# A change to a kernel

A Trainium2 kernel in raw Bass. Each change is traced through the code before it is run; then its result is given, and at the end why.

## The inputs

From the reference program:

~~~python
kernel_name = 'mk_conv_preact_d2_conv_nhwc256_r4_504b0c'
~~~

The reference program's inputs, by name, type and shape:

~~~text
x: float32 [32, 32, 32, 64]
L0_conv_q: float32 [2, 16]
L0_conv_Wk: float32 [64, 32]
L0_conv_Wv: float32 [64, 32]
L0_conv_Wmlp: float32 [32, 4]
L0_conv_alpha: float32 []
L0_conv_We: float32 [4, 3, 3, 64, 64]
L0_conv_be: float32 [4, 64]
L1_conv_Wr: float32 [64, 16]
L1_conv_br: float32 [16]
L1_conv_gamma: float32 [16]
L1_conv_beta: float32 [16]
L1_conv_mean: float32 [16]
L1_conv_var: float32 [16]
L1_conv_Ws: float32 [16, 144]
L1_conv_bs: float32 [144]
L1_conv_Wi: float32 [64, 64]
L1_conv_bi: float32 [64]
~~~

## The kernel

This version passes the check below. Parts that the changes do not touch are left out, as marked.

~~~python
from contextlib import ExitStack
import numpy as np
import concourse.bass as bass
from concourse import mybir
F32 = mybir.dt.float32
F32R = mybir.dt.float32r
BF16 = mybir.dt.bfloat16
ALU = mybir.AluOpType
ACT = mybir.ActivationFunctionType
AX = mybir.AxisListType
B, H, W, C = 32, 32, 32, 64
S = H * W
NP = B // 2
GP = NP // 2
HW = S // 2
PW = W + 2
PS = PW * PW
K = 4
HEADS, DH = 2, 16
D = HEADS * DH
STEPS = 3
PHASES = 2 * STEPS
TEMP = 1.5
TAPS = 9
CR = 16
G16 = 16
GN_EPS = 1e-5
BN_EPS = 1e-3
PARTS = 3
AR = PARTS * 4 * GP
RR = 98
T = S // 128
CH = 4
PROLOGUE_USES = (
    [("turn", k) for k in range(CH)] + [("gn", 0)] + [("turn", k) for k in range(CH, GP)] + [("gn", 1), ("scores",)]
    + [("spread", i, n) for i in range(CH) for n in range(2)] + [("gn", 2)]
    + [("spread", i, n) for i in range(CH, GP) for n in range(2)]
    + [("logits",), ("map", 0), ("gn", 3)]
)
POOLS = (0, 2, 3, 3, 3, 3, 2, 0)
POOL_TAPS = {0: (), 2: (3, 7), 3: (3, 8, 13)}
LOGITS_SLOT = 6
assert sum(POOLS) == GP * HEADS
def slot_uses(j, last=False):
    if last:
        return [(("map", j + 1), 0)] if j < GP - 1 else [(("gn", 4), 2 * TAPS - 1)]
    uses = [(("map", (j + 1) % GP), 0)]
    if j == 0:
        uses += [(("scores",), 6)]
    first = sum(POOLS[:j])
    uses += [(("spread", (first + m) // HEADS, (first + m) % HEADS), POOL_TAPS[POOLS[j]][m]) for m in range(POOLS[j])]
    if j == LOGITS_SLOT:
        uses += [(("logits",), 12)]
    return uses
PHASE_USES = [key for j in range(GP) for key, _ in slot_uses(j)]
LAST_USES = [key for j in range(GP) for key, _ in slot_uses(j, True)]
assert len(PHASE_USES) % 2 == 0
RESIDUAL = [k for j in range(GP) for k in ([j] if j < 2 else [j, GP + j - 2])] + [NP - 2, NP - 1]
class Use:
    def __init__(self, p, key):
        if isinstance(p, int) and p == -1:
            at = PROLOGUE_USES.index(key)
            self.unit, self.before, self.full = at % 2, at // 2, at + 1
        elif isinstance(p, int) and p == PHASES - 1:
            at = len(PROLOGUE_USES) + p * len(PHASE_USES) + LAST_USES.index(key)
            self.unit, self.before, self.full = at % 2, at // 2, at + 1
        else:
            at = len(PROLOGUE_USES) + PHASE_USES.index(key)
            self.unit = at % 2
            self.before = p * (len(PHASE_USES) // 2) + at // 2
            self.full = p * len(PHASE_USES) + at + 1
        self.freed = self.before + 1
class Steps:
    def __init__(self, eng, sem):
        self.eng, self.sem, self.base, self.n = eng, sem, 0, 0
    def start(self, base):
        self.base, self.n = base, 0
    def then(self, instruction):
        self.n += 1
        instruction.then_inc(self.sem, 1)
        self.eng.wait_ge(self.sem, self.base + self.n)
BF16_ONE = 0x3F80
SOFT_STEPS, ROUTE_STEPS = 7, 23
POW_STEP = 3
DIRECT = 4
LO_DVE = (1, 3, 6)
LO_POOL = tuple(t for t in range(TAPS) if t != DIRECT and t not in LO_DVE)
SPLIT = tuple(t for t in range(TAPS) if t != DIRECT)
PRODS = 6
RING = 4
R_AFTER = 5
LAG = 4
assert 2 * TAPS % PRODS == 0 and len(SPLIT) % RING == 0
def build(nc, A, out):
    ctx = ExitStack()
    with ctx:
        def sb(name, shape, dt=F32):
            return ctx.enter_context(nc.sbuf_tensor(name, shape, dt))
        def sem(name):
            return ctx.enter_context(nc.semaphore(name))
        xin = sb("xin", [128, NP, S])
        x = sb("x", [128, NP, S])
        with ExitStack() as routed_only:
            experts = routed_only.enter_context(nc.sbuf_tensor("experts", [128, K, TAPS * C], F32))
            work = routed_only.enter_context(nc.sbuf_tensor("work", [128, S], F32))
            parts = routed_only.enter_context(nc.sbuf_tensor("parts", [AR, 2, S], BF16))
# ... lines 107 to 162 left out
        conv = ctx.enter_context(nc.psum_tensor("conv", [128, 2, S], F32))
        att = ctx.enter_context(nc.psum_tensor("att", [128, 2, S], F32))
# ... lines 165 to 183 left out
        nmr_ready = sem("nmr_ready")
        x_ready = sem("x_ready")
        soft_step = sem("soft_step")
        negmax_ready = sem("negmax_ready")
# ... lines 188 to 228 left out
        def pad_flat(t, n):
            return t[:, n, :, :].rearrange("p a b -> p (a b)")[:, 0:S]
# ... lines 231 to 233 left out
        def prod_slot(s, kk):
            return (s * TAPS + kk) % PRODS
        def img(ap):
            return ap.rearrange("p (a b) -> p a b", a=H)
        def inner(padded, p, s):
            return padded[p, s, 1:H + 1, 1:W + 1]
# ... lines 240 to 242 left out
        def halves():
            return ((h, slice(h * HW, (h + 1) * HW)) for h in range(2))
        CONSTS = [
# ... lines 246 to 260 left out
        LATE_CONSTS = [(st_sum, A["c_sum"]), (st_ws[AR:RR, :], A["bs"].partition_broadcast(2))]
        LATE_CONSTS += [(st_ws[CR * a:CR * a + CR, :], A["Ws"]) for a in range(2 * PARTS)]
        BLOCKS = [(wi[64 * n:64 * n + 64, 64 * n:64 * n + 64], A["Wi"]) for n in range(2)]
        BLOCKS += [(wr[64 * n:64 * n + 64, 32 * a + CR * n:32 * a + CR * n + CR], A["Wr"])
                   for n in range(2) for a in range(PARTS)]
        CONSTS_IN = 16 * (len(CONSTS) + len(BLOCKS))
        ZEROS = 3
        block = ctx.enter_context(nc.Block())
        @block.sync
        def _(eng):
            def load_pair(k, n):
                for m in range(2):
                    eng.dma_start(xpix[n][:, :, 64 * m:64 * m + 64],
                                  A["x"][2 * k + m, :, :].rearrange("(p t) c -> p t c", t=T)).then_inc(pix_in[n], 16)
# ... lines 275 to 281 left out
            for n in range(GP):
                eng.wait_ge(att_full, Use(-1, ("turn", n)).full)
                load_pair(GP + n, n)
            eng.wait_ge(x1_step, RESIDUAL.index(2) + 1)
            for dst, src in LATE_CONSTS:
                eng.dma_start(dst, src).then_inc(late_consts_in, 16)
            def store_pair(k, n, uses):
                eng.wait_ge(misc_free, uses)
                for m in range(2):
                    eng.dma_start(out[2 * k + m, :, :].rearrange("(p t) c -> p t c", t=T),
                                  pix[n][:, :, 64 * m:64 * m + 64]).then_inc(stored[n], 16)
            with eng.Fori(0, GP - 1) as i:
                for n in range(2):
                    store_pair(2 * i + n, n, 6 * i + 3 * n + 8)
            for n in range(2):
                store_pair(NP - 2 + n, n, 3 * NP + n)
            for n in range(2):
                eng.wait_ge(stored[n], 2 * 16 * GP)
        @block.tensor
        def _(eng):
            def claim(use):
                if not (isinstance(use.before, int) and use.before == 0):
                    eng.wait_ge(att_free[use.unit], use.before)
            def turn(k):
                if k < GP:
                    use = Use(-1, ("turn", k))
                    claim(use)
                    unit, full = att[:, use.unit, :], att_full
                else:
                    unit, full = conv[:, k % 2, :], second_turned
                    if k >= GP + 2:
                        eng.wait_ge(second_emptied, k - GP - 1)
                eng.wait_ge(pix_in[k % GP], 32 * (k // GP + 1))
                for t in range(T):
                    last = nc.tensor.transpose(unit[:, 128 * t:128 * t + 128], xpix[k % GP][:, t, :], ident[:, :])
                last.then_inc(full, 1)
            def group_average(p, c, lo_k, hi_k, value):
                use = Use(p, ("gn", c))
                claim(use)
                eng.wait_ge(mv_ready, value)
                nc.tensor.matmul(att[:, use.unit, 0:2 * (hi_k - lo_k)], pair_avg[:, :], mv[:, lo_k:hi_k, :],
                                 start=True, stop=True).then_inc(att_full, 1)
            def scores(p, a, g):
                use = Use(p, ("scores",))
                claim(use)
                prologue = isinstance(a, int) and a == 0
                if not prologue:
                    eng.wait_ge(x_ready, NP + 2 * GP * p)
                for i in range(GP):
                    if prologue:
                        eng.wait_ge(x_ready, i + 1)
                    for h, cols in halves():
                        last = nc.tensor.matmul(att[0:AR, use.unit, cols], wq8[:, AR * i:AR * i + AR],
                                                x[:, g * GP + i, cols], start=(i == 0), stop=(i == GP - 1))
                last.then_inc(att_full, 1)
            def spread(p, a, g, i, n):
                use = Use(p, ("spread", i, n))
                claim(use)
                if i == 0 and n == 0:
                    eng.wait_ge(parts_ready, a + 1)
                for h, cols in halves():
                    last = nc.tensor.matmul(att[:, use.unit, cols], spread_sel[:, 3 * i + n, :], parts[:, g, cols],
                                            start=True, stop=True)
                last.then_inc(att_full, 1)
            def attention_map(p, g, i):
                use = Use(p, ("map", i))
                claim(use)
                for h, cols in halves():
                    last = nc.tensor.matmul(att[:, use.unit, cols], spread_sel[:, 3 * i + 2, :], parts[:, g, cols],
                                            start=True, stop=True)
                last.then_inc(att_full, 1)
            def logits(p, a):
                use = Use(p, ("logits",))
                claim(use)
                eng.wait_ge(gated_ready, a + 1)
                nc.tensor.matmul(att[:, use.unit, 0:GP * K], same_image[:, :],
                                 zt[:, 0, :, :], start=True, stop=True).then_inc(att_full, 1)
            def convolve(p, j, a, g, final=False):
                q = p * GP + j
                s = j % 2
                for at in range(2 * TAPS):
                    n, t = divmod(at, TAPS)
                    kh, kw = divmod(t, 3)
                    if t == 0:
                        eng.wait_ge(xlo_ready, 2 * q + 1 + n)
                        eng.wait_ge(wlo_ready, 2 * q + 1 + n)
                        eng.wait_ge(x_ready, NP + 2 * q - 1 + n)
                    for h, cols in halves():
                        last = nc.tensor.matmul(
                            conv[:, n, cols], ws[n][:, s, t, :],
                            xs[n][:, s, kh + 16 * h:kh + 16 * h + 16, kw:kw + W],
                            start=(t == 0), stop=(t == TAPS - 1))
                    if t == TAPS - 1:
                        last.then_inc(conv_full, 1)
                    for key, behind in slot_uses(j, final):
                        if behind == at:
                            if key[0] == "map":
                                attention_map(p, a[1] if key[1] == 0 else g, key[1])
                            elif key[0] == "gn":
                                group_average(p, 4, 0, GP, NP + RESIDUAL.index(GP - 1) + 1)
                            elif key[0] == "scores":
                                scores(p, a[0], a[1])
                            elif key[0] == "spread":
                                spread(p, a[0], a[1], key[1], key[2])
                            elif key[0] == "logits":
                                logits(p, a[0])
            eng.wait_ge(turn_consts_in, 32)
            for key in PROLOGUE_USES:
                if key[0] == "turn":
                    turn(key[1])
                elif key[0] == "gn":
                    group_average(-1, key[1], CH * key[1], CH * key[1] + CH, CH * key[1] + CH)
                elif key[0] == "scores":
                    eng.wait_ge(setup_done, 1)
                    scores(-1, 0, 0)
                elif key[0] == "spread":
                    spread(-1, 0, 0, key[1], key[2])
                    if key[2] == 1:
                        turn(GP + key[1])
                elif key[0] == "logits":
                    logits(-1, 0)
                else:
                    attention_map(-1, 0, 0)
            eng.wait_ge(second_emptied, GP)
            with eng.Fori(0, PHASES - 1) as p:
                g = eng.snap(p % 2)
                ng = eng.snap((p + 1) % 2)
                for j in range(GP):
                    convolve(p, j, (p + 1, ng), g)
            for j in range(GP):
                convolve(PHASES - 1, j, None, (PHASES - 1) % 2, final=True)
            def project(k, s, m, weights, rows):
                if not (isinstance(m, int) and m == 0):
                    eng.wait_ge(misc_free, m)
                eng.wait_ge(xn_ready, k + 1)
                for h, cols in halves():
                    last = nc.tensor.matmul(att[0:rows, 1, cols], weights, xn[s][:, cols], start=True, stop=True)
                last.then_inc(misc_full, 1)
            def turn_back(k, m):
                eng.wait_ge(misc_free, m)
                eng.wait_ge(fin_ready, k + 1)
                cols = fin.rearrange("c (p t) -> c t p", t=T)
                for t in range(T):
                    last = nc.tensor.transpose(att[:, 1, 128 * t:128 * t + 128], cols[:, t, :], ident[:, :])
                last.then_inc(misc_full, 1)
            def expand(k, s, kk):
                e = k * TAPS + kk
                unit = (s * TAPS + kk) % 2
                if kk == 0:
                    eng.wait_ge(rstk_ready, k + 1)
                if not (isinstance(k, int) and k == 0 and kk < 2):
                    eng.wait_ge(prod_ready, e - 1)
                for h, cols in halves():
                    last = nc.tensor.matmul(conv[:, unit, cols], wse[:, kk, :], rstk[s][0:RR, cols],
                                            start=True, stop=True)
                last.then_inc(exp_full, 1)
            def add_up(k, s, kk):
                if kk == 0 and not (isinstance(k, int) and k == 0):
                    eng.wait_ge(fin_ready, k)
                if kk == DIRECT:
                    eng.wait_ge(prod_ready, k * TAPS + kk + 1)
                    passes = [(sum_sel[:, kk, :].bitcast(F32), prod[prod_slot(s, kk)])]
                else:
                    if kk in LO_DVE:
                        eng.wait_ge(lo_dve_ready, k * len(LO_DVE) + LO_DVE.index(kk) + 1)
                    else:
                        eng.wait_ge(lo_pool_ready, k * len(LO_POOL) + LO_POOL.index(kk) + 1)
                    slot = SPLIT.index(kk) % RING
                    passes = [(sum_sel[:, kk, :], hi[slot]), (sum_sel[:, kk, :], lo[slot])]
                for n, (sel, src) in enumerate(passes):
# ... lines 452 to 455 left out
            def involve(k, s, first=False, last=False):
                for kk in range(TAPS):
                    expand(k, s, kk)
                    if kk >= LAG:
                        add_up(k, s, kk - LAG)
                    elif not first:
                        add_up(k - 1, 1 - s, TAPS + kk - LAG)
                    m = 2 if first else 3 * k + 2
                    if kk == LAG - 1 and not last:
                        project(k + 1, 1 - s, m, wi[:, :], 128)
                    if kk == LAG + 1 and not last:
                        project(k + 1, 1 - s, m + 1, wr[:, :], AR)
                    if kk == LAG + 3 and not first:
                        turn_back(k - 1, m if last else m + 2)
            eng.wait_ge(wse_ready, 1)
            project(0, 0, 0, wi[:, :], 128)
# ... lines 472 to 485 left out
        def _(eng):
            eng.dma_start(ident[:, :], A["c_ident"]).then_inc(turn_consts_in, 16)
            eng.dma_start(pair_avg[:, :], A["c_pair"]).then_inc(turn_consts_in, 16)
            def softplus():
                eng.wait_ge(setup, 2)
                nc.scalar.activation(sp[:, 1:2], sp[:, 0:1], ACT.Exp, scale=-1.0).then_inc(setup_act, 1)
                eng.wait_ge(setup_act, 1)
                nc.scalar.activation(sp[:, 2:3], sp[:, 1:2], ACT.Ln, bias=one[:, 0:1]).then_inc(setup_act, 1)
            def turned(k):
                if k < GP:
                    use = Use(-1, ("turn", k))
                    eng.wait_ge(att_full, use.full)
                    unit, freed = att[:, use.unit, :], att_free[use.unit]
                else:
                    eng.wait_ge(second_turned, k - GP + 1)
                    unit, freed = conv[:, k % 2, :], second_emptied
                nc.scalar.activation(xin[:, k, :].rearrange("c (p t) -> c p t", t=T),
                                     unit.rearrange("c (t p) -> c p t", t=T), ACT.Copy).then_inc(freed, 1)
            def normalise(c):
                eng.wait_ge(nmr_ready, c + 1)
                for k in range(c * CH, (c + 1) * CH):
                    nc.scalar.activation(x[:, k, :], xin[:, k, :], ACT.Identity, bias=nmr[:, k:k + 1],
                                         scale=rstd[:, k:k + 1]).then_inc(x_ready, 1)
            def exponentials(p, a):
                use = Use(p, ("scores",))
                eng.wait_ge(negmax_ready, a + 1)
                nc.scalar.activation(attn, att[0:AR, use.unit, :], ACT.Exp, bias=soft[:, 1:2],
                                     accum_out=soft[:, 2:3]).then_inc(att_free[use.unit], 1)
            def route_exp(a):
                eng.wait_ge(shifted_ready, a + 1)
                nc.scalar.activation(rt[:, 3, :, :], rt[:, 2, :, :], ACT.Exp, scale=1.0 / TEMP).then_inc(rexp_ready, 1)
            def factor(p, use, q):
                eng.wait_ge(att_full, use.full)
                if not (isinstance(q, int) and q == 0):
                    eng.wait_ge(xlo_ready, 2 * q)
                nc.scalar.activation(xm[:, :], att[:, use.unit, :], ACT.Identity, bias=one[:, 0:1],
                                     scale=gain[:, 0:1]).then_inc(att_free[use.unit], 1)
            def weights_hi(q, s, n):
                if n == 0:
                    eng.wait_ge(comb_step, K * (q + 1))
                for p in (other[n], own[n]):
                    nc.scalar.activation(ws[n][p, s, :, own[n]], comb[own[n], :, :], ACT.Copy).then_inc(whi_ready, 1)
            def x_hi(q, s, n):
                if n == 0:
                    eng.wait_ge(xm_ready, q + 1)
                nc.scalar.activation(inner(xs[n], own[n], s), img(xm[own[n], :]), ACT.Copy).then_inc(xhi_ready, 1)
            def empty_conv(q, n, row, a):
                eng.wait_ge(conv_full, 2 * q + n + 1)
                if n == 0:
                    eng.wait_ge(bias_ready, a + 1)
                nc.scalar.activation(main[other[n], :], conv[own[n], n, :], ACT.Identity,
                                     bias=bias[own[n], bass.ds(row, 1)]).then_inc(main_ready, 1)
            def phase(p, g, attend):
                for j in range(GP):
                    q = p * GP + j
                    s = (j + 1) % 2
                    ahead = j < GP - 1 or attend
                    row = g * GP + j
                    if ahead:
                        factor(p, Use(p, ("map", (j + 1) % GP)), q + 1)
                        if j == GP - 1:
                            empty_conv(q, 0, row, p)
                        weights_hi(q + 1, s, 0)
                        x_hi(q + 1, s, 0)
                    if j > 0 and not (ahead and j == GP - 1):
                        empty_conv(q, 0, row, p)
                    if ahead:
                        weights_hi(q + 1, s, 1)
                        x_hi(q + 1, s, 1)
                    if j == 0:
                        empty_conv(q, 0, row, p)
                    if attend and j == 0:
                        exponentials(p, p + 1)
                    if attend and j == LOGITS_SLOT:
                        route_exp(p + 1)
                    empty_conv(q, 1, row, p)
            for k in range(CH):
                turned(k)
            normalise(0)
            for k in range(CH, GP):
                turned(k)
            softplus()
            normalise(1)
            exponentials(-1, 0)
            for k in range(GP, GP + CH):
                turned(k)
            normalise(2)
            for k in range(GP + CH, NP):
                turned(k)
            route_exp(0)
            eng.wait_ge(setup_done, 1)
            eng.wait_ge(pads_in, 4)
            factor(-1, Use(-1, ("map", 0)), 0)
            for n in range(2):
                weights_hi(0, 0, n)
                x_hi(0, 0, n)
            normalise(3)
            with eng.Fori(0, PHASES - 1) as p:
                g = eng.snap(p % 2)
                phase(p, g, True)
            phase(PHASES - 1, (PHASES - 1) % 2, False)
            eng.wait_ge(nmr_ready, 5)
            eng.wait_ge(pads_zeroed, 4)
            def normalise2(k, s):
                nc.scalar.activation(xn[s], xin[:, k, :], ACT.Identity, bias=nmr[:, bass.ds(k, 1)],
                                     scale=rstd[:, bass.ds(k, 1)]).then_inc(xn_ready, 1)
            def empty_xi(s, m):
                eng.wait_ge(misc_full, m + 1)
                nc.scalar.activation(xip[s][:, 1:H + 1, 1:W + 1], img(att[:, 1, :]), ACT.Identity, bias=bi_s[:, 0:1])\
                    .then_inc(misc_free, 1)
            def empty_r(k, s, m):
                eng.wait_ge(misc_full, m + 1)
                if not (isinstance(k, int) and k == 0):
                    eng.wait_ge(rstk_ready, k)
                nc.scalar.activation(r96, att[0:AR, 1, :], ACT.Relu, bias=rsc[:, 3:4], scale=rsc[:, 1:2])\
                    .then_inc(misc_free, 1)
                eng.wait_ge(misc_free, m + 1)
                nc.scalar.activation(rstk[s][0:AR, :], r96, ACT.Copy).then_inc(rhi_ready, 1)
            def split_prod(k, s, kk, first):
                n = SPLIT.index(kk)
                eng.wait_ge(prod_ready, k * TAPS + kk + 1)
                if not (first and n < RING):
                    eng.wait_ge(sum_done, (k if n >= RING else k - 1) * TAPS + SPLIT[n - RING] + 1)
                nc.scalar.activation(hi[n % RING], prod[prod_slot(s, kk)], ACT.Copy).then_inc(hi_ready, 1)
            def empty_pix(k, s, m):
                eng.wait_ge(misc_full, m + 1)
                if not (isinstance(k, int) and k < 2):
                    eng.wait_ge(stored[s], (k - s) * 16)
                nc.scalar.activation(pix[s], att[:, 1, :].rearrange("p (t c) -> p t c", t=T), ACT.Copy)\
                    .then_inc(misc_free, 1)
            def involve(k, s, first=False, last=False):
                m = 2 if first else 3 * k + 2
                if not last:
                    normalise2(k + 1, 1 - s)
                for kk in range(TAPS):
                    if kk != DIRECT:
                        split_prod(k, s, kk, first)
                    if kk == 4 and not last:
                        empty_xi(1 - s, m)
                    if kk == 6 and not last:
                        empty_r(k + 1, 1 - s, m + 1)
                    if kk == 8 and not first:
                        empty_pix(k - 1, 1 - s, m if last else m + 2)
            normalise2(0, 0)
            empty_xi(0, 0)
# ... lines 631 to 641 left out
        def _(eng):
# ... lines 643 to 646 left out
            eng.wait_ge(zeroed, ZEROS)
            gn = Steps(eng, gn_step)
            def group_norm(src, lo_k, hi_k, full, freed):
                n = hi_k - lo_k
                avg = src.rearrange("p (k s) -> p k s", s=2)
                rows = mv[:, lo_k:hi_k, :]
                eng.wait_ge(full[0], full[1])
                gn.then(v.tensor_scalar(negmean[:, lo_k:hi_k], avg[:, :, 0], -1.0, None, ALU.mult))
                v.tensor_scalar(gnt[:, 1, 0:n], avg[:, :, 1], GN_EPS, None, ALU.add).then_inc(freed[0], 1)
                eng.wait_ge(freed[0], freed[1])
                gn.then(v.tensor_tensor(gnt[:, 2, 0:n], rows[:, :, 0], negmean[:, lo_k:hi_k], ALU.add))
                gn.then(v.tensor_tensor(gnt[:, 3, 0:n], gnt[:, 2, 0:n], gnt[:, 2, 0:n], ALU.mult))
                v.tensor_tensor(variance[:, lo_k:hi_k], gnt[:, 3, 0:n], gnt[:, 1, 0:n], ALU.add)\
                    .then_inc(variance_ready, 1)
            so = Steps(eng, soft_step)
            def row_max(p, a):
                use = Use(p, ("scores",))
                so.start(SOFT_STEPS * a)
                eng.wait_ge(att_full, use.full)
                so.then(v.tensor_reduce(soft[:, 0:1], att[0:AR, use.unit, :], AX.X, ALU.max))
                v.tensor_scalar(soft[:, 1:2], soft[:, 0:1], -1.0, None, ALU.mult).then_inc(negmax_ready, 1)
            def softmax(p, a, g):
                use = Use(p, ("scores",))
                eng.wait_ge(att_free[use.unit], use.freed)
                so.then(v.reciprocal(soft[:, 3:4], soft[:, 2:3]))
                so.then(v.tensor_scalar(attn, attn, soft[:, 3:4], None, ALU.mult))
                so.then(v.tensor_copy(parts[:, g, :], attn))
                so.then(v.tensor_tensor(attn, attn, parts[:, g, :], ALU.subtract))
                so.then(v.tensor_copy(parts[32:64, g, :], attn[32:64, :]))
                so.then(v.tensor_copy(parts[64:AR, g, :], attn[64:AR, :]))
                assert so.n == SOFT_STEPS
                v.tensor_tensor(parts[64:AR, g, :], attn[64:AR, :], parts[64:AR, g, :], ALU.subtract)\
                    .then_inc(parts_ready, 1)
            def pool(p, a, g, i, n):
                use = Use(p, ("spread", i, n))
                if i == 0 and n == 0:
                    eng.wait_ge(parts_ready, a + 1)
                else:
                    before = Use(p, ("spread", i - 1 + n, 1 - n))
                    eng.wait_ge(att_free[before.unit], before.freed)
                eng.wait_ge(att_full, use.full)
                v.scalar_tensor_tensor(work[:, :], att[:, use.unit, :], 1.0, x[:, g * GP + i, :], ALU.mult, ALU.mult,
                                       accum_out=pooled[:, i, n:n + 1]).then_inc(att_free[use.unit], 1)
            def bc(ap, axis, shape):
                return ap.unsqueeze(axis).to_broadcast(shape)
            def route(p, a, g):
                sh = [128, GP, K]
                r = Steps(eng, route_step)
                r.start(ROUTE_STEPS * a)
                for n in range(HEADS):
                    use = Use(p, ("spread", GP - 1, n))
                    eng.wait_ge(att_free[use.unit], use.freed)
                for n in range(HEADS):
                    r.then(v.tensor_tensor(zt[:, n, :, :], bc(pooled[:, :, n], 2, sh), bc(gate[:, n, :], 1, sh), ALU.mult))
                v.tensor_tensor(zt[:, 0, :, :], zt[:, 0, :, :], zt[:, 1, :, :], ALU.add).then_inc(gated_ready, 1)
                use = Use(p, ("logits",))
                eng.wait_ge(att_full, use.full)
                ok = allowed[:, g, :, :]
                v.tensor_tensor(rt[:, 0, :, :], att[:, use.unit, 0:GP * K].rearrange("p (i k) -> p i k", k=K), ok,
                                ALU.mult).then_inc(att_free[use.unit], 1)
                eng.wait_ge(att_free[use.unit], use.freed)
                r.then(v.tensor_scalar(rt[:, 1, :, :], ok, -1.0, 1e9, ALU.add, ALU.mult))
                r.then(v.tensor_tensor(rt[:, 0, :, :], rt[:, 0, :, :], rt[:, 1, :, :], ALU.add))
                r.then(v.tensor_reduce(rs[:, 0, :], rt[:, 0, :, :], AX.X, ALU.max))
                v.tensor_tensor(rt[:, 2, :, :], rt[:, 0, :, :], bc(rs[:, 0, :], 2, sh), ALU.subtract)\
                    .then_inc(shifted_ready, 1)
                eng.wait_ge(rexp_ready, a + 1)
                r.then(v.tensor_reduce(rs[:, 1, :], rt[:, 3, :, :], AX.X, ALU.add))
                r.then(v.reciprocal(rs[:, 2, :], rs[:, 1, :]))
                w = rt[:, 4, :, :]
                r.then(v.tensor_tensor(w, rt[:, 3, :, :], bc(rs[:, 2, :], 2, sh), ALU.mult))
                full = [128, GP, K, K]
                wj, we = bc(w, 2, full), bc(w, 3, full)
                r.then(v.tensor_tensor(cmp[:, 0, :, :, :], wj, we, ALU.is_gt))
                r.then(v.tensor_tensor(cmp[:, 1, :, :, :], wj, we, ALU.is_equal))
                r.then(v.tensor_tensor(cmp[:, 2, :, :, :], cmp[:, 1, :, :, :], bc(earlier[:, :, :], 1, full), ALU.mult))
                r.then(v.tensor_tensor(cmp[:, 1, :, :, :], cmp[:, 2, :, :, :], cmp[:, 0, :, :, :], ALU.add))
                r.then(v.tensor_reduce(rt[:, 5, :, :], cmp[:, 1, :, :, :], AX.X, ALU.add))
                r.then(v.tensor_scalar(rt[:, 6, :, :], rt[:, 5, :, :], 1.5, None, ALU.is_lt))
                r.then(v.tensor_tensor(rt[:, 7, :, :], w, rt[:, 6, :, :], ALU.mult))
                r.then(v.tensor_reduce(rs[:, 3, :], rt[:, 7, :, :], AX.X, ALU.add))
                r.then(v.tensor_scalar(rs[:, 4, :], rs[:, 3, :], 1e-9, None, ALU.add))
                r.then(v.reciprocal(rs[:, 5, :], rs[:, 4, :]))
                r.then(v.tensor_tensor(wsel[:, :, :], rt[:, 7, :, :], bc(rs[:, 5, :], 2, sh), ALU.mult))
                r.then(v.tensor_scalar(rt[:, 8, :, :], rt[:, 5, :, :], 0.5, None, ALU.is_lt))
                some = allowed[:, g, :, 0:K - 1]
                r.then(v.tensor_tensor(rt[:, 9, :, 0:K - 1], some, rt[:, 8, :, 0:K - 1], ALU.subtract))
                r.then(v.tensor_scalar(some, rt[:, 9, :, 0:K - 1], 0.0, 1.0, ALU.max, ALU.min))
                r.then(v.tensor_tensor(rt[:, 10, :, :], wsel[:, :, :], bc(be_s[:, :], 1, sh), ALU.mult))
                assert r.n == ROUTE_STEPS
                v.tensor_reduce(bias[:, bass.ds(g * GP, GP)] if not isinstance(g, int) else bias[:, g * GP:(g + 1) * GP],
                                rt[:, 10, :, :], AX.X, ALU.add).then_inc(bias_ready, 1)
            def modulate(p, g, i, q):
                use = Use(p, ("map", i))
                eng.wait_ge(att_free[use.unit], use.freed)
                v.tensor_tensor(xm[:, :], xm[:, :], x[:, g * GP + i, :], ALU.mult).then_inc(xm_ready, 1)
            def combine(i, q):
                if not (isinstance(q, int) and q == 0):
                    eng.wait_ge(wlo_ready, 2 * q)
                cflat = comb[:, :, :].rearrange("p a b -> p (a b)")
                v.tensor_scalar(cflat, experts[:, 0, :], wsel[:, i, 0:1], None, ALU.mult).then_inc(comb_step, 1)
                for e in range(1, K):
                    eng.wait_ge(comb_step, K * q + e)
                    v.scalar_tensor_tensor(cflat, experts[:, e, :], wsel[:, i, e:e + 1], cflat, ALU.mult, ALU.add)\
                        .then_inc(comb_step, 1)
            def add_lo(q, n, row):
                eng.wait_ge(main_ready, 2 * q + n + 1)
                v.tensor_tensor(x[own[n], row, :], main[other[n], :], conv[other[n], n, :], ALU.add)\
                    .then_inc(x_ready, 1)
            def channel_stats(k):
                for n in range(2):
                    gn.then(v.bn_stats(stats[:, k, n, :], xin[:, k, n * HW:(n + 1) * HW]))
                v.bn_aggr(mv[:, k, :], stats[:, k, :, :]).then_inc(mv_ready, 1)
            def turned_stats(k):
                if k < GP:
                    use = Use(-1, ("turn", k))
                    eng.wait_ge(att_free[use.unit], use.freed)
                else:
                    eng.wait_ge(second_emptied, k - GP + 1)
                channel_stats(k)
            def chunk_norm(c):
                use = Use(-1, ("gn", c))
                group_norm(att[:, use.unit, 0:2 * CH], CH * c, CH * c + CH, (att_full, use.full),
                           (att_free[use.unit], use.freed))
            def residual(n):
                k = RESIDUAL[n]
                eng.wait_ge(x_ready, NP + 2 * GP * (PHASES - 1) + (2 * (k - GP + 1) if k >= GP else 0))
                v.tensor_tensor(xin[:, k, :], xin[:, k, :], x[:, k, :], ALU.add).then_inc(x1_step, 1)
                eng.wait_ge(x1_step, n + 1)
                channel_stats(k)
            def constants_ready():
# ... lines 778 to 788 left out
                        p = slice(64 * n, 64 * n + 64)
                        dst = wq8[p, :].rearrange("p (i r) -> p i r", r=AR + 4)[:, :, 32 * part + 2 * n:32 * part + 2 * n + 2]
                        st.then(v.tensor_scalar(dst, wq[p, :].unsqueeze(1).to_broadcast([64, GP, HEADS]),
                                                DH ** -0.5, None, ALU.mult))
                st.then(v.tensor_tensor(
                    tmp32[:, :, :, :],
                    wv_s[:, :].rearrange("p (n d) -> p n d", n=HEADS).unsqueeze(2).to_broadcast([128, HEADS, K, DH]),
                    wm_s[:, :].rearrange("p (n d k) -> p n k d", n=HEADS, d=DH), ALU.mult))
                st.then(v.tensor_reduce(gate[:, :, :], tmp32[:, :, :, :], AX.X, ALU.add))
                eng.wait_ge(setup_pool, 2)
                st.then(v.tensor_tensor(rsc[:, 1:2], rsc[:, 2:3], rpar[:, 1:2], ALU.mult))
                st.then(v.tensor_tensor(rsc[:, 2:3], rpar[:, 0:1], rpar[:, 3:4], ALU.subtract))
                st.then(v.scalar_tensor_tensor(rsc[:, 3:4], rsc[:, 2:3], rsc[:, 1:2], rpar[:, 2:3], ALU.mult, ALU.add))
                eng.wait_ge(setup_act, 2)
                st.then(v.tensor_scalar(sp[:, 3:4], alpha[:, :], 0.0, sp[:, 2:3], ALU.max, ALU.add))
                st.then(v.tensor_scalar(gain[:, :], sp[:, 3:4], float(S) / HEADS, None, ALU.mult))
                v.memset(allowed[:, :, :, :], 1.0).then_inc(setup_done, 1)
            gn.start(0)
            for c in range(2):
                for k in range(CH * c, CH * c + CH):
                    turned_stats(k)
                chunk_norm(c)
            constants_ready()
            row_max(-1, 0)
            softmax(-1, 0, 0)
            for i in range(GP):
                for n in range(HEADS):
                    pool(-1, 0, 0, i, n)
                turned_stats(GP + i)
                if i == CH - 1:
                    chunk_norm(2)
            route(-1, 0, 0)
            combine(0, 0)
            modulate(-1, 0, 0, 0)
            chunk_norm(3)
            combine(1, 1)
            def phase(p, g, ng, attend):
                for j in range(GP):
                    q = p * GP + j
                    row = g * GP + j
                    if j < GP - 1:
                        modulate(p, g, j + 1, q + 1)
                    elif attend:
                        combine(0, q + 1)
                        modulate(p, ng, 0, q + 1)
                    pools = [key for key, _ in slot_uses(j) if attend and key[0] == "spread"]
                    early = 2 if j == LOGITS_SLOT else 1
                    for key in pools[:early]:
                        pool(p, p + 1, ng, key[1], key[2])
                    if attend and j == 0:
                        row_max(p, p + 1)
                    add_lo(q, 0, row)
                    if attend and j == 0:
                        softmax(p, p + 1, ng)
                    for key in pools[early:]:
                        pool(p, p + 1, ng, key[1], key[2])
                    if attend and j == LOGITS_SLOT:
                        route(p, p + 1, ng)
                    if not attend:
                        residual(RESIDUAL.index(j))
                        if j >= 2:
                            residual(RESIDUAL.index(j) + 1)
                    if j < GP - 2:
                        combine(j + 2, q + 2)
                    elif attend and j == GP - 1:
                        combine(1, q + 2)
                    add_lo(q, 1, row)
            with eng.Fori(0, PHASES - 1) as p:
                g = eng.snap(p % 2)
                ng = eng.snap((p + 1) % 2)
                phase(p, g, ng, True)
            phase(PHASES - 1, (PHASES - 1) % 2, None, False)
            late = Steps(eng, late_setup)
            eng.wait_ge(late_consts_in, 16 * len(LATE_CONSTS))
            late.then(v.tensor_copy(sum_sel[:, :, :].rearrange("p a b -> p (a b)"), st_sum))
            late.then(v.tensor_copy(
                st_exp.rearrange("p (g j t) -> p g j t", g=G16, j=C // G16),
                st_ws.rearrange("p (g t) -> p g t", g=G16).unsqueeze(2).to_broadcast([RR, G16, C // G16, TAPS])))
            for n in range(2):
                late.then(v.tensor_scalar(st_bd[:, :, 64 * n:64 * n + 64], st_exp.rearrange("p (t c) -> p t c", t=TAPS),
                                        masks[:, n:n + 1], None, ALU.mult))
            hi_of = wse[:, :, :].rearrange("p a b -> p (a b)")
            bd = st_bd.rearrange("p t c -> p (t c)")
            late.then(v.tensor_copy(hi_of, bd))
            late.then(v.tensor_tensor(bd, bd, hi_of.bitcast(F32), ALU.subtract))
            late.then(v.tensor_scalar(bd, bd, masks[:, 2:3], None, ALU.mult))
            v.scalar_tensor_tensor(hi_of, hi_of.bitcast(F32), masks[:, 3:4], bd, ALU.mult, ALU.add).then_inc(wse_ready, 1)
            use = Use(PHASES - 1, ("gn", 4))
            group_norm(att[:, use.unit, 0:2 * GP], 0, GP, (att_full, use.full), (att_free[use.unit], use.freed))
            for n in range(2):
                v.memset(xip[n], 0.0).then_inc(pads_zeroed, 1)
                v.memset(rstk[n][AR:RR, :].bitcast(F32), 1.0).then_inc(pads_zeroed, 1)
            residual(NP - 2)
            residual(NP - 1)
            def product(k, s, kk, first, second):
                e = k * TAPS + kk
                unit = (s * TAPS + kk) % 2
                kh, kw = divmod(kk, 3)
                eng.wait_ge(exp_full, e + 1)
                if kk == 0:
                    eng.wait_ge(misc_free, 1 if first else 3 if second else 3 * k)
                old = (kk - PRODS) % TAPS
                before = k if kk >= PRODS else k - 1
                if not (first and kk < PRODS):
                    if old == DIRECT:
                        eng.wait_ge(sum_done, before * TAPS + old + 1)
                    elif old in LO_POOL:
                        eng.wait_ge(lo_pool_ready, before * len(LO_POOL) + LO_POOL.index(old) + 1)
                    else:
                        eng.wait_ge(lo_dve_ready, before * len(LO_DVE) + LO_DVE.index(old) + 1)
                v.tensor_tensor(img(prod[prod_slot(s, kk)]), img(conv[:, unit, :]), xip[s][:, kh:kh + H, kw:kw + W], ALU.mult)\
                    .then_inc(prod_ready, 1)
            def split_lo(k, s, kk):
                slot = SPLIT.index(kk) % RING
                eng.wait_ge(hi_ready, k * len(SPLIT) + SPLIT.index(kk) + 1)
                v.tensor_tensor(lo[slot], prod[prod_slot(s, kk)], hi[slot].bitcast(F32), ALU.subtract).then_inc(lo_dve_ready, 1)
            def finish(k, m):
                eng.wait_ge(sum_done, TAPS * (k + 1))
                if m is not None:
                    eng.wait_ge(misc_full, m)
                v.tensor_tensor(fin, att[:, 0, :], xin[:, k, :], ALU.add).then_inc(fin_ready, 1)
            def involve(k, s, first=False, second=False):
                for kk in range(TAPS):
                    product(k, s, kk, first, second)
                    if kk - 2 in LO_DVE:
                        split_lo(k, s, kk - 2)
                    if kk == LAG - 1 and not first:
                        finish(k - 1, None if second else 3 * k + 2)
            involve(0, 0, first=True)
            group_norm(att[:, 1, 0:2 * GP], GP, NP, (misc_full, 5), (misc_free, 5))
# ... lines 919 to 926 left out
        def _(eng):
# ... lines 928 to 933 left out
            def inverse_root(c, lo_k, hi_k):
                n = hi_k - lo_k
                eng.wait_ge(variance_ready, c + 1)
                v.tensor_tensor(rstd[:, lo_k:hi_k], variance[:, lo_k:hi_k], mhalf[:, 0:n], ALU.pow)\
                    .then_inc(inverse_ready, 1)
                eng.wait_ge(inverse_ready, c + 1)
                v.tensor_tensor(nmr[:, lo_k:hi_k], negmean[:, lo_k:hi_k], rstd[:, lo_k:hi_k], ALU.mult)\
                    .then_inc(nmr_ready, 1)
            def split_lo(q, s):
                if isinstance(q, int) and q == 0:
                    eng.wait_ge(nmr_ready, 3)
                else:
                    eng.wait_ge(xlo_ready, 2 * q)
                for n in range(2):
# ... lines 948 to 973 left out
            def r_lo(k, s):
                if isinstance(k, int) and k == 0:
                    eng.wait_ge(nmr_ready, 5)
                else:
                    eng.wait_ge(lo_pool_ready, (k - 1) * len(LO_POOL) + LO_POOL.index(R_AFTER) + 1)
                eng.wait_ge(rhi_ready, k + 1)
                v.tensor_tensor(rstk[s][32:64, :], r96[32:64, :], rstk[s][32:64, :].bitcast(F32), ALU.subtract)\
                    .then_inc(rstk_ready, 1)
                eng.wait_ge(rstk_ready, k + 1)
            def involve(k, s, last=False):
                for kk in range(TAPS):
                    if kk in LO_POOL:
                        slot = SPLIT.index(kk) % RING
                        eng.wait_ge(hi_ready, k * len(SPLIT) + SPLIT.index(kk) + 1)
                        v.tensor_tensor(lo[slot], prod[prod_slot(s, kk)], hi[slot].bitcast(F32), ALU.subtract)\
                            .then_inc(lo_pool_ready, 1)
                    if kk == R_AFTER and not last:
                        r_lo(k + 1, 1 - s)
            r_lo(0, 0)
# ... lines 993 to 1001 left out
def constants():
    rows = np.arange(AR)
    spread = np.zeros((AR, GP, 3, 128), np.float32)
    for i in range(GP):
        for image in range(2):
            for head in range(HEADS):
                hit = rows % 32 == 4 * i + 2 * image + head
                spread[hit, i, head, 64 * image:64 * image + 64] = 1
                spread[hit, i, 2, 64 * image:64 * image + 64] = 1
    ch = np.arange(128)
    total = np.zeros((128, TAPS, 128), np.float32)
    for t in range(TAPS):
        for c in range(C):
            for image in range(2):
                total[64 * image + c, t, 64 * image + (t * C + c) // TAPS] = 1
    row = np.arange(RR)
    low = ((row >= 64) & (row < 96)) | (row == 97)
    masks = np.stack([(row % 32 < CR) | (row >= AR), (row % 32 >= CR) | (row >= AR), low, ~low], 1).astype(np.float32)
    return {
        "c_spread": spread.reshape(AR, -1).astype(np.uint16) * np.uint16(BF16_ONE),
        "c_ident": np.eye(128, dtype=np.float32),
        "c_pair": np.where(ch[:, None] // 2 == ch // 2, 0.5, 0).astype(np.float32),
# ... lines 1024 to 1028 left out
def kernel(**inputs):
# ... lines 1030 to 1032 left out
    arrays = {
# ... lines 1034 to 1037 left out
        "rpar": np.ascontiguousarray(np.tile(np.stack(
# ... lines 1039 to 1044 left out
    A = {n: nc.dram_tensor("in_" + n, v.shape, mybir.dt.from_np(v.dtype), kind="ExternalInput").ap()
         for n, v in arrays.items()}
    out = nc.dram_tensor("out", (B, S, C), F32, kind="ExternalOutput").ap()
# ... lines 1048 to 1051 left out
~~~

## The check

Each version is built for the chip and then run in the instruction-level simulator with its race detector on. The run must end, and the outputs must be finite and agree with the reference within bounds. A version can fail by a data race, a semaphore race, a deadlock, NaN or inf, wrong values, a read of memory that it has not written, or a refusal by the build. The simulator fills memory that was never written with NaN and refuses most reads of bytes that still belong to an earlier tile. The race detector takes semaphore waits and drains, with what follows from them, as order. Queue order serves between TensorE's matmuls and transposes, except in the row-tile case below; on another engine it does not order a compute instruction's write after an earlier compute instruction's read, whatever the distance. It also counts as data races, when nothing orders them, two engines on one PSUM bank and 32-partition quadrant, reads included; two matmuls from different row tiles of one tiling mode into one bank and quadrant; and two Pool instructions in which different Q7 cores both read or both write the same 16 partitions, the cores being counted from each operand's start partition. A wait on an engine's compute instruction covers its earlier compute instructions. Most reads of SBUF or PSUM bytes last written under another tensor's name are refused, padding included.

## Change 1, to the kernel above

~~~diff
--- before.py
+++ after.py
@@ -37,20 +37,18 @@
     + [("spread", i, n) for i in range(CH, GP) for n in range(2)]
     + [("logits",), ("map", 0), ("gn", 3)]
 )
-POOLS = (0, 2, 3, 3, 3, 3, 2, 0)
-POOL_TAPS = {0: (), 2: (3, 7), 3: (3, 8, 13)}
+POOLS = (0, 3, 3, 3, 3, 3, 1, 0)
+POOL_TAPS = {0: (), 1: (3,), 3: (3, 8, 13)}
 LOGITS_SLOT = 6
 assert sum(POOLS) == GP * HEADS
 def slot_uses(j, last=False):
     if last:
         return [(("map", j + 1), 0)] if j < GP - 1 else [(("gn", 4), 2 * TAPS - 1)]
-    uses = [(("map", (j + 1) % GP), 0)]
-    if j == 0:
-        uses += [(("scores",), 6)]
+    uses = [(("map", 1), -1), (("scores",), -1)] if j == 0 else [(("map", (j + 1) % GP), 0)]
     first = sum(POOLS[:j])
     uses += [(("spread", (first + m) // HEADS, (first + m) % HEADS), POOL_TAPS[POOLS[j]][m]) for m in range(POOLS[j])]
     if j == LOGITS_SLOT:
-        uses += [(("logits",), 12)]
+        uses += [(("logits",), 9)]
     return uses
 PHASE_USES = [key for j in range(GP) for key, _ in slot_uses(j)]
 LAST_USES = [key for j in range(GP) for key, _ in slot_uses(j, True)]
@@ -326,10 +324,9 @@
                 claim(use)
                 prologue = isinstance(a, int) and a == 0
                 if not prologue:
-                    eng.wait_ge(x_ready, NP + 2 * GP * p)
+                    eng.wait_ge(x_ready, NP)
                 for i in range(GP):
-                    if prologue:
-                        eng.wait_ge(x_ready, i + 1)
+                    eng.wait_ge(x_ready, i + 1 if prologue else NP + 2 * GP * (p - 1) + 2 * (i + 1))
                     for h, cols in halves():
                         last = nc.tensor.matmul(att[0:AR, use.unit, cols], wq8[:, AR * i:AR * i + AR],
                                                 x[:, g * GP + i, cols], start=(i == 0), stop=(i == GP - 1))
@@ -356,9 +353,23 @@
                 eng.wait_ge(gated_ready, a + 1)
                 nc.tensor.matmul(att[:, use.unit, 0:GP * K], same_image[:, :],
                                  zt[:, 0, :, :], start=True, stop=True).then_inc(att_full, 1)
+            def beside(p, j, at, a, g, final):
+                for key, behind in slot_uses(j, final):
+                    if behind == at:
+                        if key[0] == "map":
+                            attention_map(p, a[1] if key[1] == 0 else g, key[1])
+                        elif key[0] == "gn":
+                            group_average(p, 4, 0, GP, NP + RESIDUAL.index(GP - 1) + 1)
+                        elif key[0] == "scores":
+                            scores(p, a[0], a[1])
+                        elif key[0] == "spread":
+                            spread(p, a[0], a[1], key[1], key[2])
+                        elif key[0] == "logits":
+                            logits(p, a[0])
             def convolve(p, j, a, g, final=False):
                 q = p * GP + j
                 s = j % 2
+                beside(p, j, -1, a, g, final)
                 for at in range(2 * TAPS):
                     n, t = divmod(at, TAPS)
                     kh, kw = divmod(t, 3)
@@ -373,18 +384,7 @@
                             start=(t == 0), stop=(t == TAPS - 1))
                     if t == TAPS - 1:
                         last.then_inc(conv_full, 1)
-                    for key, behind in slot_uses(j, final):
-                        if behind == at:
-                            if key[0] == "map":
-                                attention_map(p, a[1] if key[1] == 0 else g, key[1])
-                            elif key[0] == "gn":
-                                group_average(p, 4, 0, GP, NP + RESIDUAL.index(GP - 1) + 1)
-                            elif key[0] == "scores":
-                                scores(p, a[0], a[1])
-                            elif key[0] == "spread":
-                                spread(p, a[0], a[1], key[1], key[2])
-                            elif key[0] == "logits":
-                                logits(p, a[0])
+                    beside(p, j, at, a, g, final)
             eng.wait_ge(turn_consts_in, 32)
             for key in PROLOGUE_USES:
                 if key[0] == "turn":
@@ -553,9 +553,9 @@
                         weights_hi(q + 1, s, 1)
                         x_hi(q + 1, s, 1)
                     if j == 0:
+                        if attend:
+                            exponentials(p, p + 1)
                         empty_conv(q, 0, row, p)
-                    if attend and j == 0:
-                        exponentials(p, p + 1)
                     if attend and j == LOGITS_SLOT:
                         route_exp(p + 1)
                     empty_conv(q, 1, row, p)
@@ -832,15 +832,14 @@
                         combine(0, q + 1)
                         modulate(p, ng, 0, q + 1)
                     pools = [key for key, _ in slot_uses(j) if attend and key[0] == "spread"]
-                    early = 2 if j == LOGITS_SLOT else 1
-                    for key in pools[:early]:
+                    for key in pools[:1]:
                         pool(p, p + 1, ng, key[1], key[2])
                     if attend and j == 0:
                         row_max(p, p + 1)
-                    add_lo(q, 0, row)
                     if attend and j == 0:
                         softmax(p, p + 1, ng)
-                    for key in pools[early:]:
+                    add_lo(q, 0, row)
+                    for key in pools[1:]:
                         pool(p, p + 1, ng, key[1], key[2])
                     if attend and j == LOGITS_SLOT:
                         route(p, p + 1, ng)
~~~

### Trace

1. Hunks, in order.
   - `POOLS`, `POOL_TAPS` and `slot_uses`: move pools between slots, put `("map", 1)` and `("scores",)` of slot 0 at tap -1, and put logits at 9 instead of 12.
   - `scores`: waits on `x_ready` at `NP`, then once per image pair.
   - `beside`: the inline dispatch becomes a function, called before tap 0 and after each tap.
   - ACT slot 0: `exponentials` goes ahead of `empty_conv(q, 0, ...)`.
   - DVE: at most one early pool in every slot, and `softmax` ahead of `add_lo(q, 0, row)`.
   - Touched: `att` units 0/1 (two banks each), `att_free`, `att_full`, `x_ready`, `parts`, `attn`, `soft`. No allocation changes.

2. Tables. The sum is 0+3·5+1+0 = 16 = GP·HEADS, so the assert holds. `PHASE_USES` is map1, scores, then in slots 1 to 5 a map and three spreads each (20), then map7, spread(7,1), logits, map0. That is 26, even. `PROLOGUE_USES` has 11+8+1+8+3 = 31 entries. Phase index 0 (map1) is global 31, unit 1, before 15; scores is 32, unit 0, before 16. Each phase adds 13 per unit. `PHASE_USES` order must equal PE emission order: within a slot the taps are -1,-1 or 0,3,8,13 or 0,3,9 or 0, all nondecreasing, and ties go in list order. They agree. `POOL_TAPS` has keys 0, 1 and 3, and these are all that occur.

3. Last phase. `slot_uses(j, True)` holds only taps 0 and 17, so `beside(..., -1, ...)` emits nothing and `a=None` is never indexed. For `("map", j+1)` with j<7, `key[1]` is never 0. `LAST_USES` is unchanged.

4. Does scores read finished rows? It reads `x[:, g * GP + i, cols]` with g=(p+1)%2. At p=0 these are rows 8..15, written by `normalise(2)` and `normalise(3)`; `wait_ge(x_ready, NP)` asks for 16. The per-pair values are 16-16+2(i+1) = 2..16, already met. At p=1, i=0 the wait is 18: `add_lo(0,1)` makes exactly the 18th increment, after both partition halves of row 0. At i=7 it is 32, `add_lo(7,1)`. At p=4, i=7: 16+48+16 = 80 = 16+2·32, the end of phase 3. Phase p-1 wrote half (p-1)%2 = (p+1)%2, the half read.

5. Can a different increment meet these waits? ACT makes the first 16 increments, DVE the rest. DVE's first `add_lo` waits on `main_ready`, which ACT gives after `normalise(3)` in its program, and a wait covers earlier ones. So 17 and up are only DVE's, in order.

6. Deadlock at the moved scores. PE now stops before `convolve(p, 0)` until `add_lo(8p-1, 1)`. DVE ends slot 7 with combine(0), modulate(0), `add_lo(q,0)`, `combine(1, q+2)`, `add_lo(q,1)`. `combine(1, q+2)` needs `wlo_ready` 2(q+2), Pool's work on q+1, fed by `weights_hi`/`x_hi` of q+1 in ACT slot 7. ACT slot 7 needs map0 (PE slot 7 tap 0), `comb_step` from combine(0), `xm_ready` from the modulate, and `conv_full` of slot 7. None asks for a PE instruction of the next slot. Pool's waits for its conv split are left out. For p=0, the 16 increments need gn 3, which PE issued in the prologue.

7. Slot 0 cross-engine chain. PE: map1 claims unit 1 (last used by logits, freed in `route`, or at p=0 by map0, freed by ACT). Scores claims unit 0 (map0, freed by `factor`, or gn 3, freed by DVE). ACT: factor(map1), weights and x_hi, with `xm_ready` from DVE's modulate; then `exponentials` waits on `negmax_ready`. DVE: modulate, `row_max` on scores' `att_full`, softmax on ACT's free, then `add_lo(q,0)` on `main_ready`. ACT reaches `empty_conv` directly after exponentials. No cycle: exponentials needs only `row_max`, which stands before `softmax` and `add_lo` on DVE.

8. Did softmax rely on the `main_ready` wait in `add_lo`? It writes `parts[:, ng]`, last read by PE maps up to map7 of phase p-1. `row_max` waits on `att_full` of scores, a later PE instruction, so those reads are covered. `attn` and `soft[:, 2:3]` come from ACT under `wait_ge(att_free[use.unit], use.freed)`. The next exponentials' rewrite of `attn` waits on a later `negmax_ready`, covering the last softmax read. Steps count 1+6 = 7.

9. Early map1. It reads `parts[:, g]`, completed before the previous phase's spread wait on `parts_ready`. Factor overwrites `xm` only after `xlo_ready` 2(q+1). This closes.

10. Three-pool slots, slot 1 as example. map2 idx2 unit 1 claims after factor(map1). spread(0,0) idx3 unit 0 at tap 3 claims after exponentials and waits on `parts_ready` p+2, from slot 0's softmax. spread(0,1) idx4 unit 1 at tap 8 claims after factor(map2) in ACT slot 1, which needs no later PE tap. spread(1,0) idx5 unit 0 at 13 claims after pool(0,0), which DVE runs before `add_lo(q,0)`. The tap-8 spread comes after `conv_full` has been raised, so the one remaining early pool does not block PE. In slot 2, map3 takes unit 1 after pool(0,1), and spread(1,1) takes unit 0 after pool(1,0). Slots 3 to 5 repeat.

11. Slot 6. map7 idx22 unit 1; spread(7,1) idx23 unit 0 at tap 3, after pool(7,0) of slot 5; logits idx24 unit 1 at tap 9, after factor(map7); map0 idx25 unit 0, after pool(7,1). Logits at 9 waits on `gated_ready`, which needs `add_lo(q,0)`, hence `conv_full` 2q+1 from tap 8. Tap 8 is already issued. ACT has `empty_conv(q,0)` ahead of `route_exp`. With logits ahead of tap 8 this would need a second look; at 9 it holds.

12. Same-engine hazards on DVE. `work` is rewritten by consecutive pools, each after `att_free` of the preceding spread, whose keys give the right use: before (7,1) it is (7,0), idx21 unit 0. `route` waits for both before reading `pooled`. `wsel` is rewritten by route after combine(7) of slot 5 read it: `add_lo(q,0)` in slot 6 waits on `main_ready`, which follows ACT's `weights_hi` wait on `comb_step`. That `add_lo` still stands before route.

13. Rows of `x` written later. `add_lo` in phase p+1 overwrites rows scores read in phase p; DVE waited on scores' `att_full`. Pools' reads are covered by route's waits.

14. PSUM. Scores accumulates in `att` unit 0's two banks, each with its own start, and conv has separate banks; the waits between its matmuls do not split the group. ACT reads after `negmax_ready`, so DVE and ACT never share the banks at once.

15. New wait values use `p - 1`, which is -1 at p=0 inside an expression; the totals are 2..16. Eight more register values appear on the PE queue; nothing printed shows a limit on them.

16. Weighing. No fault is found. The riskiest new access is scores' read of `x` row by row before `convolve(p, 0)`; it is closed by `NP + 2 * GP * (p - 1) + 2 * (i + 1)` together with the `NP` wait. The remaining doubts are Pool's unseen waits and the register arithmetic. The forecast is a pass.

Verdict before the run: it passes the check (chance of passing: 88 in 100).

### Result

The version passed the check.

## Why change 1 passed

A near version failed with a data race:

~~~text
RaceCondition: Single-core race (core 0)
WRITE(x) without proper synchronization with prior op READ(x) which is PE instruction #194, but this WRITE is only synchronized with PE instructions through #183.
Prior Instruction I-560 :  PE Matmult out=[dt.float32@att_set:[[2048, 96], [1, 512]]] in=[dt.float32@x_set:R[PE_tmp_558][[16384, 128], [1, 512]], dt.float32@wq8_set+384:[[800, 128], [1, 96]]] start_tensor_calc=False stop_tensor_calc=False tile_size=(128, 128) tile_position=(0, 0) 
[cut]
~~~

From that version to this one:

~~~diff
--- before.py
+++ after.py
@@ -324,4 +324,6 @@
                 claim(use)
                 prologue = isinstance(a, int) and a == 0
+                if not prologue:
+                    eng.wait_ge(x_ready, NP)
                 for i in range(GP):
                     eng.wait_ge(x_ready, i + 1 if prologue else NP + 2 * GP * (p - 1) + 2 * (i + 1))
~~~

At `p = 0` the looped `scores` reads rows 8 to 15 of `x`, and ACT's `normalise` writes these. The per-pair term `NP + 2 * GP * (p - 1) + 2 * (i + 1)` counts two `add_lo` increments per pair, so there it gives only 2, 4, ..., 16. ACT, however, gives one increment per row: row 12 needs 13, while `i = 4` asks for 10. The line `eng.wait_ge(x_ready, NP)` asks for all 16 first. From `p = 1` on, the per-pair values 18 to 32 and upward match the `add_lo` pairs.

The near version differs only by lacking that wait. Its message names a PE read with `wq8_set+384`. As 384 = 4·96, this is `i = 4`, row 12 at `p = 0`. The WRITE is not named; likely it is ACT's `normalise(3)`. Rows 8 to 11 were already ordered: `("map", 1)` claims unit 1 after ACT's `factor(-1, ...)`, which follows `normalise(2)`. That fits the first race falling at `i = 4`. The kernel before the change waited for `NP + 2 * GP * p`, which is 16 at `p = 0`.

The deciding rule, from the code and the message, is that a semaphore wait must reach the increment given for the very row read, unless another wait or a drain already orders that read.

On a chip. No chip run of this version is shown, and a pass in the simulator leaves that open.

The trace in hindsight. The forecast was right. Step 4 decided it, with the `NP` wait of 16 and the values 2..16, and step 16 named this read as the riskiest. Step 4 did not spell out that the per-pair values alone are too small at `p = 0`: `i = 4` asks for 10 where row 12 is the 13th increment.

Step 15 is false in "Eight more register values": eight per-pair values come in and one, `NP + 2 * GP * p`, goes, so the net is seven.

Step 6 left Pool's conv split open because its lines are left out, and step 16 left the register arithmetic open. The pass settles both for this build and simulator.

To carry over. When a wait on a semaphore is split into per-row values inside a loop, compute them for the first trip, where the rows may come from another producer with a different number of increments per row, and look for a wait that covers that trip.
